# A change to a kernel

A Trainium2 kernel in Tile. Each change is traced through the code before it is run; then its result is given, and at the end why.

## The inputs

The reference program's inputs, by name, type and shape:

~~~text
x: float32 [32, 100, 256]
ctx_1024: float32 [32, 361, 256]
L0_attn_Wq: float32 [256, 256]
L0_attn_Wk: float32 [256, 256]
L0_attn_Wv: float32 [256, 256]
L0_attn_Wo: float32 [256, 256]
L0_xattn_Wq: float32 [256, 256]
L0_xattn_bq: float32 [256]
L0_xattn_Wk: float32 [256, 256]
L0_xattn_bk: float32 [256]
L0_xattn_Wv: float32 [256, 256]
L0_xattn_bv: float32 [256]
L0_xattn_Wo: float32 [256, 256]
L0_xattn_bo: float32 [256]
L0_ffn_norm_gamma: float32 [256]
L0_ffn_slot_norm_gamma: float32 [256]
L0_ffn_slot_embeds: float32 [8, 128, 256]
L0_ffn_w1: float32 [8, 256, 1024]
L0_ffn_b1: float32 [8, 1024]
L0_ffn_w2: float32 [8, 1024, 256]
L0_ffn_b2: float32 [8, 256]
~~~

## The kernel

This version passes the check below. Parts that the changes do not touch are left out, as marked.

~~~python
from contextlib import ExitStack
import concourse.bass as bass
import concourse.tile as tile
from concourse import mybir
from concourse.masks import make_causal_mask, make_identity
from concourse._compat import with_exitstack
F32 = mybir.dt.float32
AF = mybir.ActivationFunctionType
ALU = mybir.AluOpType
# ... lines 10 to 16 stand in the diff
LN_EPS = 1e-5
@with_exitstack
def decoder_layer(ctx: ExitStack, tc: tile.TileContext, a: dict, out: bass.AP):
    nc = tc.nc
    x, cx = a["x"], a["ctx_1024"]
    B, S, D = x.shape
    SK = cx.shape[1]
    NE, NS, _ = a["L0_ffn_slot_embeds"].shape
    HID = a["L0_ffn_w1"].shape[2]
    ND = D // P
    NHC = HID // P
# ... lines 28 to 33 stand in the diff
    HG = 4
    NQ = 4
    KC = [(k, min(P, SK - k)) for k in range(0, SK, P)]
    NKF = SK // P
    def pool(name, bufs, **kw):
        return ctx.enter_context(tc.tile_pool(name=name, bufs=bufs, **kw))
    const = pool("const", 1)
    stat = pool("stat", 4)
# ... lines 42 to 49 stand in the diff
            n *= d
        pe["t"] += COL * passes * n / share
    def matmul(out, lhsT, rhs, share=1, **kw):
        tc.keep_in_program_order(nc.tensor.matmul(out, lhsT=lhsT, rhs=rhs, **kw))
        spend(rhs, 2, share)
# ... lines 55 to 65 stand in the diff
    nc.gpsimd.memset(mhalf, -0.5)
    NB1 = NE * NHC
    NROW = NB1 + 4 * ND
    cols = const.tile([P, NROW], F32, name="cols")
    gg = const.tile([P, ND], F32, name="gg")
    snT = const.tile([P, ND, NE * NS], F32, name="snT")
    BQ, BK, NGM, SGM = NB1, NB1 + ND, NB1 + 2 * ND, NB1 + 3 * ND
    half = const.tile([P, 2], F32, name="half")
# ... lines 74 to 80 stand in the diff
    spad = const.tile([S, NH, 32], F32, name="spad")
    wT = {}
    raws = {}
    def padded(t):
# ... lines 85 to 104 stand in the diff
        raws[nm] = raw
    def turn_raw(nm):
        raw = raws.pop(nm)
        ps = bank(f"ps{nm}")
        pv = ps.rearrange("p (c o) -> p c o", c=ND)
        for oc in range(ND):
            for dc in range(ND):
                transpose(
                    pv[:, dc, oc * P : (oc + 1) * P], raw[:, oc, dc * P : (dc + 1) * P], ident
                )
        w = const.tile([P, ND, D], F32, name=f"wT{nm}")
        nc.vector.tensor_copy(w, pv)
        wT[nm] = w
# ... lines 118 to 127 stand in the diff
            (0, a["L0_ffn_b1"].rearrange("e (c p) -> (e c) p", p=P)),
            (NGM, a["L0_ffn_norm_gamma"].rearrange("(c p) -> c p", p=P)),
            (SGM, a["L0_ffn_slot_norm_gamma"].rearrange("(c p) -> c p", p=P)),
        ):
            nc.scalar.dma_start(out=rows[r0 : r0 + src.shape[0], :], in_=src)
        for nm in ("Wk", "Wq", "Wv", "Wo"):
            w = const.tile([P, ND, D], F32, name=f"xw{nm}")
# ... lines 135 to 140 left out
        se = wpool.tile([P, NE, D], F32, tag="w1", name="se")
# ... lines 142 to 146 left out
        for base, cm, step in ((0, 1, -DK), (DK - 1, -1, DK)):
# ... lines 148 to 159 left out
    def turn_rows(rows):
        ps = bank("ps_cols")
        transpose(ps[:, :NROW], rows, ident[:NROW, :NROW])
        nc.vector.tensor_copy(cols, ps[:, :NROW])
        nc.vector.tensor_tensor(
            gg, cols[:, NGM : NGM + ND], cols[:, SGM : SGM + ND], ALU.mult
        )
# ... lines 167 to 173 stand in the diff
        nc.gpsimd.tensor_tensor(rn, n2, mhalf[:, :NE], ALU.pow)
        for e in range(NE):
# ... lines 176 to 181 stand in the diff
                for e in range(e0, e0 + 4):
                    transpose(
                        ps[:, (e - e0) * NS : (e - e0 + 1) * NS],
                        se[:, e, dc * P : (dc + 1) * P],
                        ident,
                    )
                nc.vector.tensor_scalar(
# ... lines 189 to 298 stand in the diff
            hs = slice(t * HPC, (t + 1) * HPC)
            nc.vector.tensor_tensor(
                p[:, hs, :].rearrange("n (q h) k -> n q h k", q=2),
                sc[:S, 2 * t : 2 * t + 2, : HG * S].rearrange("n q (h k) -> n q h k", h=HG),
                causal.unsqueeze(1).unsqueeze(1).to_broadcast([S, 2, HG, S]),
                ALU.add,
            )
            nc.vector.tensor_reduce(nmax[:, hs], p[:, hs, :], axis=AX.X, op=ALU.max)
# ... lines 307 to 312 left out
        rinv = spool.tile([S, NH], F32, tag="rinv", name="rinv")
        nc.vector.reciprocal(
            rinv.rearrange("n (c q r) -> n q c r", q=NQ, r=2),
            sums.rearrange("n (q c r) -> n q c r", q=NQ, r=2),
        )
        return p, widened(rinv)
    def self_turn(p):
        pTs = []
        for q in range(NQ):
            ps = bank("ps_pT")
            for i in range(HG):
# ... lines 324 to 363 stand in the diff
                transpose(
                    ps[:, k0 : k0 + n], c_sb[:n, i, dc * P : (dc + 1) * P], ident[:n, :n]
# ... lines 366 to 374 stand in the diff
                matmul(
                    ps[:, :SK], lhsT=wT["xWk"][:, dc, oc * P : (oc + 1) * P], rhs=cT[:, dc, :],
                    start=(dc == 0), stop=(dc == ND - 1),
                )
            nc.scalar.activation(
# ... lines 380 to 387 stand in the diff
                matmul(
                    ps[:n, :D], lhsT=cT[:, dc, k0 : k0 + n], rhs=wT["xWv"][:, dc, :],
                    start=(dc == 0), stop=(dc == ND - 1),
# ... lines 391 to 418 stand in the diff
        nc.vector.tensor_reduce(m, sc[:S, :, :SK], axis=AX.X, op=ALU.max, negate=True)
        for q in range(NQ):
            nc.scalar.activation(
                p[:, q, :], sc[:S, q, :SK], AF.Exp, bias=nmax[:, c, q, r : r + 1],
                accum_out=sums[:, c, q, r : r + 1],
            )
        return p
# ... lines 426 to 437 stand in the diff
                nc.vector.tensor_copy(pT[:n], ps[:n, : HG * S])
            pTs.append(pT)
            yield after(0)
        return pTs
    def cross_values(c, halves, rb, oT):
        av = bank("ps_xav")
        for r, pTs in enumerate(halves):
            for ci, (k0, n) in enumerate(KC):
                for q in range(NQ):
                    matmul(
                        av[q * 32 : (q + 1) * 32, :S],
                        lhsT=vpad[:n, ci, c * HPC + 2 * q + r, :],
                        rhs=pTs[ci][:n, q * S : (q + 1) * S],
# ... lines 451 to 574 stand in the diff
        w2 = wpool.tile([P, NHC, D], F32, tag="w2", name="w2")
        nc.sync.dma_start(out=w2, in_=a["L0_ffn_w2"][e].rearrange("(c p) d -> p c d", p=P))
        b2 = wpool.tile([P, D], F32, tag="b2", name="b2", bufs=2)
# ... lines 578 to 607 stand in the diff
        for e in range(NE):
# ... lines 609 to 615 stand in the diff
            nc.vector.tensor_reduce(
                k.mx[:, e, :], ps[:, :nt].rearrange("m (b n) -> m b n", b=nb),
                axis=AX.X, op=ALU.max,
            )
            yield after(0)
# ... lines 621 to 663 stand in the diff
        dT = wk.tile([P, GM, S], F32, tag="dT", name="dT")[:, :nb]
        nc.vector.tensor_tensor(
            dT, lt3, k.mx[:, e, :].unsqueeze(2).to_broadcast([P, nb, S]), ALU.subtract
        )
        cT = wk.tile([P, NTM], F32, tag="cT", name="cT", bufs=3)[:, : k.nt]
        nc.gpsimd.tensor_tensor(cT, k.lt[e], k.nmB, ALU.add)
        nc.scalar.activation(dT, dT, AF.Exp)
# ... lines 671 to 673 left out
        ri = stat.tile([P, GM], F32, tag="ri", name="ri")[:, :nb]
        nc.vector.reciprocal(ri, sm)
        nc.gpsimd.tensor_tensor(dT, dT, ri.unsqueeze(2).to_broadcast([P, nb, S]), ALU.mult)
        yield after(6)
        pd = bank("pd")
        for b in range(nb):
            transpose(pd[:S, b * NS : (b + 1) * NS], dT[:, b, :], ident)
# ... lines 681 to 687 stand in the diff
                matmul(
                    sl[:, b * NS : (b + 1) * NS],
                    lhsT=k.xn[:, b, dc * P : (dc + 1) * P],
                    rhs=disp[:, b * NS : (b + 1) * NS],
                    start=True, stop=True,
                )
            nc.vector.tensor_scalar(
                slT[:, dc, :], sl[:, : nb * NS], cols[:, NGM + dc : NGM + dc + 1], None, ALU.mult
            )
# ... lines 697 to 702 stand in the diff
        n = k.nb * NS
        hT = []
        for hc in range(NHC):
            ph_ = ps_b.tile([P, GM * NS], F32, tag="big", name="ph")
            for dc in range(ND):
                matmul(
                    ph_[:, :n], lhsT=w1[:, dc, hc * P : (hc + 1) * P], rhs=slT[:, dc, :],
                    start=(dc == 0), stop=(dc == ND - 1),
# ... lines 711 to 717 stand in the diff
            hT.append(h)
            between(True)
        for b0 in range(0, k.nb, 2):
            m = min(2, k.nb - b0)
            po = ps_b.tile([P, 2, D], F32, tag="big", name="pe")
            for i in range(m):
                sl = slice((b0 + i) * NS, (b0 + i + 1) * NS)
# ... lines 725 to 734 left out
            def combine(b0=b0, m=m, eo=eo):
# ... lines 736 to 747 left out
                if e == NE - 1:
                    bs = slice(b0, b0 + m)
                    nc.sync.dma_start(
                        out=out[FIRST[g] + b0 : FIRST[g] + b0 + m].rearrange("b n d -> n b d"),
                        in_=xg[g][:, bs],
                    )
# ... lines 754 to 788 stand in the diff
        routing = None
        def clear(exps, first):
            if exps is None or SIZES[g] < GM:
                return True
            if first:
                return left[True] * col <= exps[0]
            return left[False] * 2 * COL * D + 2 >= exps[1] - 2
# ... lines 796 to 821 stand in the diff
_INS = [
    "x", "ctx_1024",
# ... lines 824 to 830 left out
def _rope_table(n):
    import numpy as np
    half = DK // 2
# ... lines 834 to 838 left out
    scale = np.float32(DK**-0.5)
# ... lines 840 to 863 left out
~~~

## The check

Each version is built for the chip and then run in the instruction-level simulator with its race detector on. The run must end, and the outputs must be finite and agree with the reference within bounds. A version can fail by a data race, a semaphore race, a deadlock, NaN or inf, wrong values, a read of memory that it has not written, or a refusal by the build. The simulator fills memory that was never written with NaN and refuses most reads of bytes that still belong to an earlier tile. Tile gives a tile its slot at its first write; tiles of one tag take their slots in the order in which the code first writes them, while other ready work may be reordered; a deadlock over slots is found when the kernel is built.

## Change 1, to the kernel above

~~~diff
--- before.py
+++ after.py
@@ -10,7 +10,7 @@
 AX = mybir.AxisListType
 PSUM = bass.MemoryType.PSUM
 P = 128
-SIZES = (1, 2, 2, 3, 4, 4, 4, 4, 4, 4)
+SIZES = (1, 3, 4, 4, 4, 4, 4, 4, 4)
 NH = 16
 DK = 16
 MASKED = -1e30
@@ -28,6 +28,7 @@
     NG = len(SIZES)
     assert sum(SIZES) == B
     FIRST = [sum(SIZES[:g]) for g in range(NG)]
+    WHERE = [(g, b) for g in range(NG) for b in range(SIZES[g])]
     GM = max(SIZES)
     NTM = GM * S
     HPC = P // DK
@@ -42,8 +43,17 @@
     ps_s = pool("ps_s", 1, space=PSUM)
     ps_m = pool("ps_m", 2, space=PSUM)
     ps_b = pool("ps_b", 2, space=PSUM)
+    xpool = pool("xpool", 3)
+    one = pool("one", 1)
+    two = pool("two", 2)
+    xpTp = pool("xpTp", 9)
+    spool = pool("spool", 2)
+    wpool = pool("expw", 1)
+    ltp = pool("ltp", 9)
+    ep = pool("ep", 2)
+    wk = pool("wk", 2)
     COL = 0.00084
-    pe = {"t": 0.0, "free": [0.0, 0.0]}
+    pe = {"t": 0.0, "free": [0.0, 0.0], "scores": 0.0, "stretch": 1.0}
     def spend(ap, passes, share):
         n = 1
         for d in ap.shape[1:]:
@@ -55,11 +65,40 @@
     def transpose(out, in_, identity):
         tc.keep_in_program_order(nc.tensor.transpose(out, in_, identity))
         spend(identity, 1, 1)
-    def bank(name, drain=2.2):
+    def bank(name, drain=2.4):
         pe["free"] = [pe["free"][1], max(pe["free"][0], pe["t"]) + drain]
         return ps_m.tile([P, 512], F32, tag="mm", name=name)
-    def after(us, exps=None):
-        return pe["t"] + us, exps
+    def after(us, when=None):
+        return pe["t"] + us * pe["stretch"], None, when
+    def scores_after(t, begin, end):
+        return max(t, pe["scores"]), (begin, end), None
+    def score_banks(name, held):
+        pe["scores"] = pe["t"] + held * pe["stretch"]
+        return ps_s.tile([P, NQ, 512], F32, tag="sc", name=name)
+    class Steps:
+        def __init__(self, it):
+            self.it, self.need, self.result = it, (0.0, None, None), None
+        def blocked(self):
+            return self.it is None or (self.need[2] is not None and not self.need[2]())
+        def time(self):
+            t = max(self.need[0], pe["free"][0])
+            return max(t, pe["scores"]) if self.need[1] else t
+        def fits(self):
+            return not self.blocked() and pe["t"] >= self.time()
+        def step(self):
+            try:
+                self.need = next(self.it)
+            except StopIteration as end:
+                self.it, self.result = None, end.value
+    def drive(goal, *others):
+        while goal.it:
+            open_ = [s for s in (goal, *others) if not s.blocked()]
+            ready = [s for s in open_ if s.fits()]
+            if ready:
+                ready[0].step()
+            else:
+                pe["t"] = min(s.time() for s in open_)
+        return goal.result
     ident = const.tile([P, P], F32, name="ident")
     make_identity(nc, ident)
     mhalf = const.tile([P, NE], F32, name="mhalf")
@@ -74,7 +113,7 @@
     qhalf = const.tile([P, 2], F32, name="qhalf")
     bvB = const.tile([P, D], F32, name="bvB")
     boB = const.tile([P, D], F32, name="boB")
-    rope = const.tile([P, 4, S], F32, name="rope")
+    rope = const.tile([P, 2, 2, S], F32, name="rope")
     causal = const.tile([S, S], F32, name="causal")
     ones = const.tile([S, P], F32, name="ones")
     vpad = const.tile([P, len(KC), NH, 32], F32, name="vpad")
@@ -85,20 +124,8 @@
         return t.rearrange("k (m r) (u d) -> k m (r u) d", r=2, d=DK)[:, :, 0::3, :]
     def pairs(t):
         return t.rearrange("k (m r d) -> k m r d", r=2, d=DK)
-    xpool = pool("xpool", 3)
-    tokp = pool("tokp", 3)
-    featp = pool("featp", 2)
-    headp = pool("headp", 1)
-    seqp = pool("seqp", 2)
-    w400 = pool("w400", 10)
-    spool = pool("spool", 2)
-    wpool = pool("expw", 1)
-    ltp = pool("ltp", 9)
-    ep = pool("ep", 2)
-    wk = pool("wk", 2)
-    xg = {}
     def load_raw(nm):
-        raw = wk.tile([P, ND, D], F32, tag="hT", name=f"raw{nm}", bufs=9)
+        raw = wk.tile([P, ND, D], F32, tag="hT", name=f"raw{nm}", bufs=NHC)
         nc.scalar.dma_start(
             out=raw, in_=a[f"L0_attn_{nm}"].rearrange("(c p) d -> p c d", p=P)
         )
@@ -118,10 +145,10 @@
     def load_constants():
         load_raw("Wk")
         load_raw("Wq")
-        nc.scalar.dma_start(out=rope, in_=a["rope"])
+        nc.scalar.dma_start(out=rope, in_=a["rope"].rearrange("p (m f) n -> p m f n", f=2))
         load_raw("Wv")
         load_raw("Wo")
-        rows = w400.tile([P, NTM], F32, tag="w", name="rows")[:NROW, :P]
+        rows = one.tile([P, P], F32, name="rows")[:NROW]
         for r0, src in (
             (BQ, a["L0_xattn_bq"].rearrange("(c p) -> c p", p=P)),
             (BK, a["L0_xattn_bk"].rearrange("(c p) -> c p", p=P)),
@@ -167,7 +194,7 @@
     def slots(se):
         n2 = stat.tile([P, NE], F32, name="n2", bufs=1)
         for e in range(NE):
-            sq = w400.tile([P, NTM], F32, tag="w", name="sq")
+            sq = xpTp.tile([P, HG * S], F32, tag="xpT", name="sq")
             nc.scalar.activation(sq[:, :D], se[:, e, :], AF.Square, accum_out=n2[:, e : e + 1])
         nc.vector.tensor_scalar(n2, n2, 1e-24, None, ALU.max)
         rn = stat.tile([P, NE], F32, name="rn", bufs=1)
@@ -176,6 +203,7 @@
             nc.vector.tensor_scalar(
                 se[:, e, :], se[:, e, :], rn[:, e : e + 1], float(D) ** 0.5, ALU.mult, ALU.mult
             )
+        yield after(10)
         for dc in range(ND):
             for e0 in range(0, NE, 4):
                 ps = bank("ps_sn")
@@ -189,110 +217,118 @@
                     snT[:, dc, e0 * NS : (e0 + 4) * NS], ps, gg[:, dc : dc + 1], None, ALU.mult
                 )
                 yield after(0)
+    xg = {}
     def load_x(g):
-        if g < NG:
+        if g < NG and g not in xg:
             t = xpool.tile([S, GM, D], F32, tag="x", name="x")[:, : SIZES[g]]
             nc.sync.dma_start(
                 out=t, in_=x[FIRST[g] : FIRST[g] + SIZES[g]].rearrange("b n d -> n b d")
             )
             xg[g] = t
-    def layer_stats(src, n, count):
-        st = stat.tile([n, GM, 6], F32, tag="bnst", name="bnst")
-        mv = stat.tile([n, GM, 2], F32, tag="bnmv", name="bnmv")[:, :count]
-        for i in range(count):
-            nc.vector.bn_stats(out=st[:, i, :], in_=src[:, i, :])
-            nc.vector.bn_aggr(out=mv[:, i, :], in_=st[:, i, :])
-        ve = stat.tile([n, GM], F32, tag="ve", name="ve")[:, :count]
-        nc.vector.tensor_scalar(ve, mv[:, :, 1], LN_EPS, None, ALU.add)
-        rstd = stat.tile([n, GM], F32, tag="rstd", name="rstd")[:, :count]
-        nc.gpsimd.tensor_tensor(rstd, ve, mhalf[:n, :count], ALU.pow)
+    def residual(b):
+        g, i = WHERE[b]
+        return xg[g][:, i, :]
+    def layer_stats(src):
+        st = stat.tile([S, 6], F32, tag="bnst", name="bnst")
+        nc.vector.bn_stats(out=st, in_=src)
+        mv = stat.tile([S, 2], F32, tag="bnmv", name="bnmv")
+        nc.vector.bn_aggr(out=mv, in_=st)
+        ve = stat.tile([S, 1], F32, tag="ve", name="ve")
+        nc.vector.tensor_scalar(ve, mv[:, 1:2], LN_EPS, None, ALU.add)
+        rstd = stat.tile([S, 1], F32, tag="rstd", name="rstd")
+        nc.gpsimd.tensor_tensor(rstd, ve, mhalf[:S, :1], ALU.pow)
         return mv, rstd
-    def transposed(xh):
-        nb = xh.shape[1]
-        xhT = featp.tile([P, ND, NTM], F32, tag="xhT", name="xhT")[:, :, : nb * S]
+    def layer_norm(b):
+        mv, rstd = layer_stats(residual(b))
+        xh = two.tile([S, D], F32, tag="xh", name="xh")
+        nc.vector.tensor_scalar(
+            xh, residual(b), mv[:, 0:1], rstd, ALU.subtract, ALU.mult
+        )
+        return xh
+    def transposed(xh, xhT):
+        ps = bank("ps_xhT")
         for dc in range(ND):
-            ps = bank("ps_xhT")
-            for b in range(nb):
-                transpose(
-                    ps[:, b * S : (b + 1) * S], xh[:, b, dc * P : (dc + 1) * P], ident[:S, :S]
-                )
-            nc.scalar.copy(xhT[:, dc, :], ps[:, : nb * S])
-            yield after(0)
+            transpose(
+                ps[:, dc * S : (dc + 1) * S], xh[:, dc * P : (dc + 1) * P], ident[:S, :S]
+            )
+        nc.scalar.copy(xhT, ps[:, : ND * S].rearrange("p (c n) -> p c n", c=ND))
+    def turned(b):
+        xh = layer_norm(b)
+        yield after(4)
+        xhT = two.tile([P, ND, S], F32, tag="xhT", name="xhT", bufs=3)
+        transposed(xh, xhT)
+        yield after(1.5)
         return xhT
-    def layer_norm(src):
-        nb = src.shape[1]
-        mv, rstd = layer_stats(src, S, nb)
-        xh = tokp.tile([S, GM, D], F32, tag="tok", name="xh")[:, :nb]
-        for b in range(nb):
-            nc.vector.tensor_scalar(
-                xh[:, b, :], src[:, b, :], mv[:, b, 0:1], rstd[:, b : b + 1],
-                ALU.subtract, ALU.mult,
-            )
-        return xh
     def widened(rinv):
         heads = rinv.shape[1]
-        wide = spool.tile([S, NH, DK], F32, tag="wide", name="wide")[:, :heads]
+        wide = two.tile([S, NH, DK], F32, tag="wide", name="wide")[:, :heads]
         nc.vector.tensor_copy(wide, rinv.unsqueeze(2).to_broadcast([S, heads, DK]))
         return wide.rearrange("n h d -> n (h d)")
     def spread(wide):
+        n = wide.shape[1] // P
         ps = bank("ps_rb")
-        transpose(ps[:, :S], wide, ident[:S, :S])
-        rb = spool.tile([P, S], F32, tag="rb", name="rb", bufs=3)
-        nc.scalar.copy(rb, ps[:, :S])
+        for c in range(n):
+            transpose(ps[:, c * S : (c + 1) * S], wide[:, c * P : (c + 1) * P], ident[:S, :S])
+        rb = two.tile([P, ND * S], F32, tag="rb", name="rb")[:, : n * S]
+        nc.scalar.copy(rb, ps[:, : n * S])
         return rb
-    def project_out(g, b, oT, w):
+    def project_out(b, oT, w):
         po = bank("ps_o")
         for dc in range(ND):
             matmul(
                 po[:S, :D], lhsT=oT[:, dc, :], rhs=w[:, dc, :],
                 start=(dc == 0), stop=(dc == ND - 1),
             )
-        nc.vector.tensor_tensor(xg[g][:, b, :], po[:S, :D], xg[g][:, b, :], ALU.add)
-    def by_sequence(t):
-        return t.rearrange("p (b n) -> p b n", n=S)
+        nc.vector.tensor_tensor(residual(b), po[:S, :D], residual(b), ALU.add)
     SWAP = [i ^ 1 for i in range(32)]
-    def rotated(nm, xhT, oc):
-        i = 0 if nm == "Wq" else 2
-        nt = xhT.shape[2]
+    def rotation(xhT):
         ps = bank("ps_qk")
-        for dc in range(ND):
-            matmul(
-                ps[:, :nt], lhsT=wT[nm][:, dc, oc * P : (oc + 1) * P], rhs=xhT[:, dc, :],
-                start=(dc == 0), stop=(dc == ND - 1),
-            )
-        t = w400.tile([P, NTM], F32, tag="w", name="ropet")[:, :nt]
-        u = w400.tile([P, NTM], F32, tag="w", name="ropeu")[:, :nt]
-        nc.vector.stream_shuffle(u, ps[:, :nt], SWAP)
-        nc.vector.tensor_tensor(
-            by_sequence(t), by_sequence(ps[:, :nt]),
-            rope[:, i, :].unsqueeze(1).to_broadcast([P, nt // S, S]), ALU.mult,
-        )
-        nc.gpsimd.tensor_tensor(
-            by_sequence(u), by_sequence(u),
-            rope[:, i + 1, :].unsqueeze(1).to_broadcast([P, nt // S, S]), ALU.mult,
-        )
-        return t, u
-    def self_v(b, xhT):
+        for m, nm in enumerate(("Wq", "Wk")):
+            for oc in range(ND):
+                at = (m * ND + oc) * S
+                for dc in range(ND):
+                    matmul(
+                        ps[:, at : at + S],
+                        lhsT=wT[nm][:, dc, oc * P : (oc + 1) * P], rhs=xhT[:, dc, :],
+                        start=(dc == 0), stop=(dc == ND - 1),
+                    )
+        def by(v):
+            return v.rearrange("p (m c n) -> p m c n", m=2, c=ND)
+        def table(f):
+            return rope[:, :, f, :].unsqueeze(2).to_broadcast([P, 2, ND, S])
+        n = 2 * ND * S
+        t = one.tile([P, n], F32, tag="ropet", name="ropet")
+        u = one.tile([P, n], F32, tag="ropeu", name="ropeu")
+        nc.vector.stream_shuffle(u, ps[:, :n], SWAP)
+        nc.vector.tensor_tensor(by(t), by(ps[:, :n]), table(0), ALU.mult)
+        nc.gpsimd.tensor_tensor(by(u), by(u), table(1), ALU.mult)
+        nc.gpsimd.tensor_tensor(t, t, u, ALU.add)
+        kT = one.tile([P, ND, 2, S], F32, tag="rotk", name="rotk")
+        for r in range(2):
+            nc.scalar.activation(
+                kT[:, :, r, :], by(t)[:, 1], AF.Copy, scale=half[:, r : r + 1]
+            )
+        return by(t)[:, 0], kT
+    def self_v(xhT):
         pv = bank("ps_v")
         for dc in range(ND):
             matmul(
-                pv[:S, :D], lhsT=xhT[:, dc, b * S : (b + 1) * S], rhs=wT["Wv"][:, dc, :],
+                pv[:S, :D], lhsT=xhT[:, dc, :], rhs=wT["Wv"][:, dc, :],
                 start=(dc == 0), stop=(dc == ND - 1),
             )
         nc.scalar.copy(padded(spad), pairs(pv[:S, :D]))
-    def self_scores(b, qT, kT):
-        tok = slice(b * S, (b + 1) * S)
-        p = seqp.tile([S, NH * S], F32, tag="p", name="p").rearrange("n (h k) -> n h k", h=NH)
+    def self_scores(qT, kT):
+        p = one.tile([S, NH, S], F32, tag="p", name="p")
         sums = spool.tile([S, NH], F32, tag="sums", name="sums")
         nmax = spool.tile([S, NH], F32, tag="nmax", name="nmax")
-        sc = ps_s.tile([P, NQ, 512], F32, tag="sc", name="sc")
+        sc = score_banks("sc", 4.5)
         for c in range(ND):
             for q in range(NQ):
                 rows_ = slice(q * 32, (q + 1) * 32)
                 matmul(
                     sc[:S, q, c * 2 * S : (c + 1) * 2 * S],
-                    lhsT=qT[rows_, c, tok],
-                    rhs=kT[rows_, c, :, tok],
+                    lhsT=qT[rows_, c, :],
+                    rhs=kT[rows_, c, :, :],
                     share=NQ, start=True, stop=True,
                 )
         for t in range(2):
@@ -324,40 +360,68 @@
                 transpose(
                     ps[:S, i * S : (i + 1) * S], p[:, q * HG + i, :], ident[:S, :S]
                 )
-            pT = w400.tile([P, HG * S], F32, tag="w", name="pT")
-            nc.scalar.copy(pT[:S], ps[:S, : HG * S])
+            pT = two.tile([S, HG * S], F32, tag="pT", name="pT", bufs=NQ)
+            nc.scalar.copy(pT, ps[:S, : HG * S])
             pTs.append(pT)
             yield after(0)
         return pTs
     def self_values(pTs, rb):
-        oT = spool.tile([P, ND, S], F32, tag="oT", name="oT")
+        av = bank("ps_av", 3.0)
         for c in range(ND):
-            av = bank("ps_av", 3.0)
             for r in range(2):
                 for q in range(NQ):
                     matmul(
-                        av[q * 32 : (q + 1) * 32, :S],
+                        av[q * 32 : (q + 1) * 32, c * S : (c + 1) * S],
                         lhsT=spad[:, c * HPC + 2 * q + r, :],
-                        rhs=pTs[q][:S, (2 * c + r) * S : (2 * c + r + 1) * S],
+                        rhs=pTs[q][:, (2 * c + r) * S : (2 * c + r + 1) * S],
                         share=NQ, start=(r == 0), stop=(r == 1),
                     )
-            nc.vector.tensor_tensor(oT[:, c, :], av[:, :S], rb[c], ALU.mult)
+        oT = one.tile([P, ND, S], F32, tag="oT", name="oT")
+        nc.vector.tensor_tensor(oT.rearrange("p c n -> p (c n)"), av[:, : ND * S], rb, ALU.mult)
+        return oT
+    selfed = set()
+    def self_attention(rows):
+        for b in range(B):
+            yield after(0, lambda: b <= state["crossed"] + 2 and WHERE[b][0] in xg)
+            if b == 0:
+                turn_raw("Wk")
+                turn_raw("Wq")
+            xhT = yield from turned(b)
+            qT, kT = rotation(xhT)
+            if b == 0:
+                turn_raw("Wv")
+                turn_rows(rows)
+                state["columns"] = True
+            rotated = after(7)[0]
             yield after(0)
-        return oT
+            self_v(xhT)
+            yield scores_after(rotated, 4.5, 8.5)
+            p, wide = self_scores(qT, kT)
+            if b == 0:
+                turn_raw("Wo")
+            yield after(9.5)
+            pTs = yield from self_turn(p)
+            yield after(0.5)
+            rb = spread(wide)
+            yield after(1.5)
+            oT = self_values(pTs, rb)
+            yield after(1.8)
+            project_out(b, oT, wT["Wo"])
+            selfed.add(b)
     ctxs = {}
-    def load_ctx(bb):
-        if bb < B and bb not in ctxs:
-            c_sb = seqp.tile([P, len(KC), D], F32, tag="ctx", name="ctx")
+    def load_ctx(b):
+        if b < B and b not in ctxs:
+            c_sb = two.tile([P, len(KC), D], F32, tag="ctx", name="ctx")
             nc.sync.dma_start(
-                out=c_sb[:, :NKF, :], in_=cx[bb, : NKF * P].rearrange("(c p) d -> p c d", p=P)
+                out=c_sb[:, :NKF, :], in_=cx[b, : NKF * P].rearrange("(c p) d -> p c d", p=P)
             )
             if SK > NKF * P:
-                nc.sync.dma_start(out=c_sb[: SK - NKF * P, NKF, :], in_=cx[bb, NKF * P :])
-            ctxs[bb] = c_sb
-    def context_turned(bb):
-        load_ctx(bb)
-        c_sb = ctxs.pop(bb)
-        cT = seqp.tile([P, ND, SK], F32, tag="ctxT", name="ctxT", bufs=1)
+                nc.sync.dma_start(out=c_sb[: SK - NKF * P, NKF, :], in_=cx[b, NKF * P :])
+            ctxs[b] = c_sb
+    def context(b):
+        load_ctx(b)
+        c_sb = ctxs.pop(b)
+        cT = one.tile([P, ND, SK], F32, tag="ctxT", name="ctxT")
         for dc in range(ND):
             ps = bank("ps_cT")
             for i, (k0, n) in enumerate(KC):
@@ -366,9 +430,9 @@
                 )
             nc.scalar.copy(cT[:, dc, :], ps[:, :SK])
             yield after(0)
-        return cT
-    def context_keys(cT):
-        kT = seqp.tile([P, ND, SK], F32, tag="kT", name="kT")
+        load_ctx(b + 1)
+        yield after(1, lambda: state["columns"])
+        kT = one.tile([P, ND, SK], F32, tag="kT", name="kT")
         for oc in range(ND):
             ps = bank("ps_kT")
             for dc in range(ND):
@@ -380,8 +444,6 @@
                 kT[:, oc, :], ps[:, :SK], AF.Identity, bias=cols[:, BK + oc : BK + oc + 1]
             )
             yield after(0)
-        return kT
-    def context_values(cT):
         for i, (k0, n) in enumerate(KC):
             ps = bank("ps_xv")
             for dc in range(ND):
@@ -391,28 +453,31 @@
                 )
             nc.vector.tensor_tensor(padded(vpad[:n, i]), pairs(ps[:n, :D]), pairs(bvB[:n]), ALU.add)
             yield after(0)
-    def cross_q(xhT, oc, qT):
-        ps = bank("ps_xq")
-        nt = xhT.shape[2]
-        for dc in range(ND):
-            matmul(
-                ps[:, :nt], lhsT=wT["xWq"][:, dc, oc * P : (oc + 1) * P], rhs=xhT[:, dc, :],
-                start=(dc == 0), stop=(dc == ND - 1),
-            )
-        for r in range(2):
-            nc.vector.tensor_scalar(
-                qT[:, oc, r, :], ps[:, :nt], cols[:, BQ + oc : BQ + oc + 1],
-                qhalf[:, r : r + 1], ALU.add, ALU.mult,
-            )
-    def cross_scores(b, c, r, kT, qT, nmax, sums):
-        p = seqp.tile([S, NH * S], F32, tag="p", name="xp")[:, : NQ * SK].rearrange(
-            "n (q k) -> n q k", q=NQ
-        )
-        sc = ps_s.tile([P, NQ, 512], F32, tag="sc", name="xsc")
+        return kT
+    def cross_q(xhT):
+        qT = one.tile([P, ND, 2, S], F32, tag="xqT", name="xqT")
+        ps = bank("ps_xq", 2.8)
+        for oc in range(ND):
+            for dc in range(ND):
+                matmul(
+                    ps[:, oc * S : (oc + 1) * S],
+                    lhsT=wT["xWq"][:, dc, oc * P : (oc + 1) * P], rhs=xhT[:, dc, :],
+                    start=(dc == 0), stop=(dc == ND - 1),
+                )
+        for oc in range(ND):
+            for r in range(2):
+                nc.vector.tensor_scalar(
+                    qT[:, oc, r, :], ps[:, oc * S : (oc + 1) * S],
+                    cols[:, BQ + oc : BQ + oc + 1], qhalf[:, r : r + 1], ALU.add, ALU.mult,
+                )
+        return qT
+    def cross_scores(c, r, kT, qT, nmax, sums):
+        p = two.tile([S, NQ, SK], F32, tag="xp", name="xp")
+        sc = score_banks("xsc", 6.5)
         for q in range(NQ):
             rows_ = slice(q * 32, (q + 1) * 32)
             matmul(
-                sc[:S, q, :SK], lhsT=qT[rows_, c, r, b * S : (b + 1) * S], rhs=kT[rows_, c, :],
+                sc[:S, q, :SK], lhsT=qT[rows_, c, r, :], rhs=kT[rows_, c, :],
                 share=NQ, start=True, stop=True,
             )
         m = nmax[:, c, :, r]
@@ -426,12 +491,12 @@
     def cross_turn(p):
         pTs = []
         for ci, (k0, n) in enumerate(KC):
-            ps = bank("ps_xpT", 2.6)
+            ps = bank("ps_xpT", 2.8)
             for q in range(NQ):
                 transpose(
                     ps[:n, q * S : (q + 1) * S], p[:, q, k0 : k0 + n], ident[:S, :S]
                 )
-            pT = w400.tile([P, HG * S], F32, tag="w", name="xpT")
+            pT = xpTp.tile([P, HG * S], F32, tag="xpT", name="xpT")
             if ci == 1:
                 nc.scalar.copy(pT[:n], ps[:n, : HG * S])
             else:
@@ -451,124 +516,45 @@
                         share=NQ, start=(r == 0 and ci == 0), stop=(r == 1 and ci == len(KC) - 1),
                     )
         nc.vector.tensor_tensor(oT[:, c, :], av[:, :S], rb, ALU.mult)
-    def attention(g):
-        nb, nt = SIZES[g], SIZES[g] * S
-        xh = layer_norm(xg[g])
-        load_ctx(FIRST[g])
-        if g == 0:
-            turn_raw("Wk")
-            turn_raw("Wq")
-        yield after(2 + 1.5 * nb)
-        xhT = yield from transposed(xh)
-        yield after(1.5)
-        qT = headp.tile([P, ND, NTM], F32, tag="rotq", name="rotq")[:, :, :nt]
-        kT = headp.tile([P, ND, 2, NTM], F32, tag="masked", name="rotk")[:, :, :, :nt]
-        for oc in range(ND):
-            for nm in ("Wk", "Wq"):
-                t, u = rotated(nm, xhT, oc)
-                if nm == "Wq":
-                    nc.gpsimd.tensor_tensor(qT[:, oc, :], t, u, ALU.add)
-                else:
-                    nc.gpsimd.tensor_tensor(t, t, u, ALU.add)
-                    for r in range(2):
-                        nc.scalar.activation(
-                            kT[:, oc, r, :], t, AF.Copy, scale=half[:, r : r + 1]
-                        )
-                yield after(0)
-        rotation = pe["t"] + 2 + 2 * nb
-        if g == 0:
-            turn_raw("Wv")
-            turn_rows(rows)
-        cT = yield from context_turned(FIRST[g])
-        if nb > 1:
-            load_ctx(FIRST[g] + 1)
-        yield after(1.5)
-        keys = {0: (yield from context_keys(cT))}
-        yield from context_values(cT)
-        again = rotation
-        turned = None
-        for s in range(nb + 1):
-            if s < nb:
-                yield max(again, pe["t"]), (4.5, 8.5)
-                p, wide = self_scores(s, qT, kT)
-                again = pe["t"] + 9
-                yield after(0)
-            if g == 0 and s == 0:
-                turn_raw("Wo")
-                yield from slots(se)
-            if s > 0:
-                self_v(s - 1, xhT)
-                yield max(turned[2], pe["t"]), None
-                pTs = yield from self_turn(turned[0])
-                yield after(1)
-                rb = [spread(turned[1][:, c * P : (c + 1) * P]) for c in range(ND)]
-                yield after(1.2)
-                valued = yield from self_values(pTs, rb)
-                yield after(1.8)
-                project_out(g, s - 1, valued, wT["Wo"])
-                yield after(0)
-            if s < nb:
-                turned = p, wide, pe["t"] + 9.5
-        yield after(1.5)
-        xh = layer_norm(xg[g])
-        nc.gpsimd.tensor_tensor(
-            xg[g], xg[g], boB[:S].unsqueeze(1).to_broadcast([S, nb, D]), ALU.add
-        )
-        yield after(2 + 1.5 * nb)
-        xhT = yield from transposed(xh)
-        yield after(1.5)
-        qT = headp.tile([P, ND, 2, NTM], F32, tag="masked", name="xqT")[:, :, :, :nt]
-        for oc in range(ND):
-            cross_q(xhT, oc, qT)
-            yield after(0)
-        quads = [(b, c, r) for b in range(nb) for c in range(ND) for r in range(2)]
-        nmax, sums, oT = {}, {}, {}
-        again = pe["t"] + 2.5
-        scored = first_half = None
+    def cross_attention(b):
+        kT = yield from context(b)
+        yield after(0, lambda: b in selfed)
+        yield after(1.2)
+        xh_steps = turned(b)
+        need = next(xh_steps)
+        nc.gpsimd.tensor_tensor(residual(b), residual(b), boB[:S], ALU.add)
+        yield need
+        xhT = yield from xh_steps
+        qT = cross_q(xhT)
+        again = after(2.2)[0]
+        nmax = spool.tile([S, ND, NQ, 2], F32, tag="xnmax", name="xnmax")
+        sums = spool.tile([S, ND, NQ, 2], F32, tag="xsums", name="xsums")
+        oT = one.tile([P, ND, S], F32, tag="xoT", name="xoT")
+        quads = [(c, r) for c in range(ND) for r in range(2)]
+        halves = []
         for i in range(len(quads) + 1):
             if i < len(quads):
-                b, c, r = quads[i]
-                if (c, r) == (0, 0):
-                    nmax[b] = spool.tile([S, ND, NQ, 2], F32, tag="nmax", name="xnmax")
-                    sums[b] = spool.tile([S, ND, NQ, 2], F32, tag="sums", name="xsums")
-                yield max(again, pe["t"]), (2.3, 5.5)
-                p = cross_scores(b, c, r, keys[b], qT, nmax[b], sums[b])
-                again = pe["t"] + 6.5
-                yield after(0)
+                yield scores_after(again, 2.3, 5.5)
+                p = cross_scores(*quads[i], kT, qT, nmax, sums)
+                again = pe["scores"]
             if i > 0:
-                b, c, r = quads[i - 1]
-                yield max(scored[1], pe["t"]), None
-                pTs = yield from cross_turn(scored[0])
-                if r == 0:
-                    first_half = pTs
-                    if c == 1 and b + 1 < nb:
-                        cT = yield from context_turned(FIRST[g] + b + 1)
-                        if b + 2 < nb:
-                            load_ctx(FIRST[g] + b + 2)
-                        yield after(1.5)
-                        keys[b + 1] = yield from context_keys(cT)
-                else:
-                    rinv = spool.tile([S, HPC], F32, tag="rinv", name="xrinv")
-                    nc.vector.reciprocal(rinv, sums[b][:, c].rearrange("n q r -> n (q r)"))
+                yield max(before[1], pe["t"]), None, None
+                halves.append((yield from cross_turn(before[0])))
+                c, r = quads[i - 1]
+                if r == 1:
+                    rinv = spool.tile([S, HPC], F32, tag="xrinv", name="xrinv")
+                    nc.vector.reciprocal(rinv, sums[:, c].rearrange("n q r -> n (q r)"))
                     wide = widened(rinv)
                     yield after(1)
                     rb = spread(wide)
                     yield after(1.2)
-                    if c == 0:
-                        oT[b] = spool.tile([P, ND, S], F32, tag="oT", name="xoT")
-                    cross_values(c, (first_half, pTs), rb, oT[b])
-                    if c == 1:
-                        done = pe["t"] + 2
-                        if b + 1 < nb:
-                            yield after(0)
-                            yield from context_values(cT)
-                        yield max(done, pe["t"]), None
-                        project_out(g, b, oT.pop(b), wT["xWo"])
-                    yield after(0)
+                    cross_values(c, halves, rb, oT)
+                    halves = []
             if i < len(quads):
-                scored = p, again
-        yield after(1.5)
-        yield from prepare(g)
+                before = p, again
+        yield after(1.8)
+        project_out(b, oT, wT["xWo"])
+        state["crossed"] = b
     def load_expert(e):
         w1 = wpool.tile([P, ND, HID], F32, tag="w1", name="w1")
         nc.sync.dma_start(out=w1, in_=a["L0_ffn_w1"][e].rearrange("(c p) h -> p c h", p=P))
@@ -578,30 +564,38 @@
         nc.sync.dma_start(out=b2, in_=a["L0_ffn_b2"][e].partition_broadcast(P))
         return w1, w2, b2
     class Group:
-        pass
+        def __init__(self, g):
+            self.nb, self.nt = SIZES[g], SIZES[g] * S
+            self.xn = ep.tile([S, GM, D], F32, tag="xn", name="xn")[:, : self.nb]
+            self.xnT = one.tile([P, ND, NTM], F32, tag="xnT", name="xnT")[:, :, : self.nt]
     groups = {}
-    def prepare(g):
-        k = groups[g] = Group()
-        nb, nt = SIZES[g], SIZES[g] * S
-        k.nb, k.nt = nb, nt
-        mv, rstd = layer_stats(xg[g], S, nb)
-        q = stat.tile([S, GM], F32, tag="q", name="q")[:, :nb]
-        nc.vector.tensor_scalar(q, mv[:, :, 1], float(D), None, ALU.mult)
+    def tokens(k, i, b):
+        mv, rstd = layer_stats(residual(b))
+        q = stat.tile([S, 1], F32, tag="q", name="q")
+        nc.vector.tensor_scalar(q, mv[:, 1:2], float(D), None, ALU.mult)
         nc.vector.tensor_tensor(q, q, rstd, ALU.mult)
         nc.vector.tensor_tensor(q, q, rstd, ALU.mult)
         nc.vector.tensor_scalar(q, q, 1e-24, None, ALU.max)
-        r = stat.tile([S, GM], F32, tag="r", name="r")[:, :nb]
-        nc.gpsimd.tensor_tensor(r, q, mhalf[:S, :nb], ALU.pow)
+        r = stat.tile([S, 1], F32, tag="r", name="r")
+        nc.gpsimd.tensor_tensor(r, q, mhalf[:S, :1], ALU.pow)
         nc.vector.tensor_scalar(r, r, float(D) ** 0.5, None, ALU.mult)
         nc.vector.tensor_tensor(r, r, rstd, ALU.mult)
-        k.xn = tokp.tile([S, GM, D], F32, tag="tok", name="xn")[:, :nb]
-        for b in range(nb):
-            nc.vector.tensor_scalar(
-                k.xn[:, b, :], xg[g][:, b, :], mv[:, b, 0:1], r[:, b : b + 1],
-                ALU.subtract, ALU.mult,
-            )
-        yield after(4 + 1.5 * nb)
-        xnT = yield from transposed(k.xn)
+        nc.vector.tensor_scalar(
+            k.xn[:, i, :], residual(b), mv[:, 0:1], r, ALU.subtract, ALU.mult
+        )
+    def prepare(g):
+        k = Group(g)
+        nb, nt = k.nb, k.nt
+        def turn_tokens(i):
+            transposed(k.xn[:, i, :], k.xnT[:, :, i * S : (i + 1) * S])
+        for i in range(nb):
+            yield from cross_attention(FIRST[g] + i)
+            yield after(0)
+            tokens(k, i, FIRST[g] + i)
+            if i > 0:
+                turn_tokens(i - 1)
+        yield after(7, lambda: state["slots"].it is None and state["routed"] >= NE - 1)
+        turn_tokens(nb - 1)
         yield after(1.5)
         k.lt = [ltp.tile([P, NTM], F32, tag="lt", name="lt")[:, :nt] for _ in range(NE)]
         k.mx = ep.tile([P, NE, GM], F32, tag="mx", name="mx")[:, :, :nb]
@@ -609,7 +603,7 @@
             ps = bank("ps_lt")
             for dc in range(ND):
                 matmul(
-                    ps[:, :nt], lhsT=snT[:, dc, e * NS : (e + 1) * NS], rhs=xnT[:, dc, :],
+                    ps[:, :nt], lhsT=snT[:, dc, e * NS : (e + 1) * NS], rhs=k.xnT[:, dc, :],
                     start=(dc == 0), stop=(dc == ND - 1),
                 )
             nc.scalar.copy(k.lt[e], ps[:, :nt])
@@ -621,43 +615,38 @@
         nm = stat.tile([S, GM], F32, tag="cnm", name="cnm")[:, :nb]
         cs = stat.tile([S, GM], F32, tag="cs", name="cs")[:, :nb]
         diag = wk.tile([S, GM, S], F32, tag="diag", name="diag", bufs=1)[:, :nb]
-        again = pe["t"] + 1.5
+        turned_ = after(1.5)[0]
         for b0 in range(0, nb, 2):
             m = min(2, nb - b0)
-            yield max(again, pe["t"]), (2.5, 6)
-            ps = ps_s.tile([P, NQ, 512], F32, tag="sc", name="ps_l").rearrange(
-                "n (b h) s -> n b (h s)", b=2
-            )
+            yield scores_after(turned_, 2.8, 6)
+            ps = score_banks("ps_l", 6.5).rearrange("n (b h) s -> n b (h s)", b=2)
             for i in range(m):
                 for e in range(NE):
                     transpose(
                         ps[:S, i, e * NS : (e + 1) * NS],
                         k.lt[e][:, (b0 + i) * S : (b0 + i + 1) * S], ident,
                     )
-                yield after(0)
             nc.vector.tensor_reduce(
                 nm[:, b0 : b0 + m], ps[:S, :m], axis=AX.X, op=ALU.max, negate=True
             )
             for i in range(m):
                 b = b0 + i
-                ex = wk.tile([S, NE * NS], F32, tag="ex", name="ex", bufs=1)
                 nc.scalar.activation(
-                    ex, ps[:S, i], AF.Exp, bias=nm[:, b : b + 1], accum_out=cs[:, b : b + 1]
+                    ps[:S, i], ps[:S, i], AF.Exp, bias=nm[:, b : b + 1], accum_out=cs[:, b : b + 1]
                 )
                 nc.vector.tensor_scalar(
                     diag[:, b, :], ident[:S, :S], nm[:, b : b + 1], None, ALU.mult
                 )
-            again = pe["t"] + 6
-        yield max(again, pe["t"]), None
+        yield after(3.5)
         k.ci = ep.tile([S, GM], F32, tag="cinv", name="cinv")[:, :nb]
         nc.vector.reciprocal(k.ci, cs)
         ps = bank("ps_nm")
         matmul(
             ps[:, :nt], lhsT=ones, rhs=diag.rearrange("k b n -> k (b n)"), start=True, stop=True
         )
-        k.nmB = ep.tile([P, NTM], F32, tag="nmB", name="nmB")[:, :nt]
+        k.nmB = one.tile([P, NTM], F32, tag="nmB", name="nmB", bufs=2)[:, :nt]
         nc.scalar.copy(k.nmB, ps[:, :nt])
-        yield after(1)
+        groups[g] = k
     def route(k, e):
         nb = k.nb
         lt3 = k.lt[e].rearrange("m (b n) -> m b n", b=nb)
@@ -681,7 +670,7 @@
         disp = wk.tile([S, GM * NS], F32, tag="disp", name="disp", bufs=1)[:, : nb * NS]
         nc.vector.tensor_copy(disp, pd[:S, : nb * NS])
         yield after(2)
-        slT = wk.tile([P, ND, GM * NS], F32, tag="slT", name="slT")[:, :, : nb * NS]
+        slT = wk.tile([P, ND, GM * NS], F32, tag="slT", name="slT", bufs=1)[:, :, : nb * NS]
         for dc in range(ND):
             sl = bank("sl")
             for b in range(nb):
@@ -697,6 +686,7 @@
             if dc + 1 < ND:
                 yield after(0)
         return slT, cT
+    late = []
     def run_expert(g, e, w, slT, cT, between):
         w1, w2, b2 = w
         k = groups[g]
@@ -711,7 +701,7 @@
                 )
                 if dc + 1 < ND:
                     between(True)
-            h = wk.tile([P, GM * NS], F32, tag="hT", name="hT", bufs=9)
+            h = wk.tile([P, GM * NS], F32, tag="hT", name="hT", bufs=NHC)
             nc.scalar.activation(
                 h[:, :n], ph_[:, :n], AF.Gelu, bias=cols[:, e * NHC + hc : e * NHC + hc + 1]
             )
@@ -754,35 +744,24 @@
             while late:
                 late.pop(0)[1]()
             late.append((pe["t"] + 1.5, combine))
-    class Steps:
-        def __init__(self, it):
-            self.it, self.need, self.result = it, (0.0, None), None
-        def step(self):
-            try:
-                self.need = next(self.it)
-            except StopIteration as end:
-                self.it, self.result = None, end.value
-        def finish(self):
-            while self.it:
-                self.step()
-            return self.result
-    def fits(need):
-        return pe["t"] >= max(need, pe["free"][0])
-    late = []
     load_x(0)
     rows, se = load_constants()
     make_constants()
     load_ctx(0)
-    Steps(attention(0)).finish()
     load_x(1)
+    state = {"crossed": -1, "slots": Steps(slots(se)), "routed": NE, "columns": False}
+    own = Steps(self_attention(rows))
+    drive(Steps(prepare(0)), own, state["slots"])
     w = load_expert(0)
-    ready = Steps(route(groups[0], 0)).finish()
+    ready = drive(Steps(route(groups[0], 0)))
     todo = [(g, e) for g in range(NG) for e in range(NE)]
     steps = None
     for i, (g, e) in enumerate(todo):
         if e == 0:
             load_x(g + 2)
-            steps = Steps(attention(g + 1) if g + 1 < NG else iter(()))
+            state["routed"] = 0
+            steps = Steps(prepare(g + 1) if g + 1 < NG else iter(()))
+            pe["stretch"] = 1.2 if SIZES[g] == GM else 1.0
         nxt = todo[i + 1] if i + 1 < len(todo) else None
         col = COL * SIZES[g] * NS * 2
         left = {True: ND * NHC, False: NHC * SIZES[g]}
@@ -796,26 +775,27 @@
         def between(first):
             nonlocal routing
             left[first] -= 1
-            if late and fits(late[0][0]):
+            if late and pe["t"] >= max(late[0][0], pe["free"][0]):
                 late.pop(0)[1]()
             if not first and nxt is not None:
                 if routing is None and left[False] <= NHC * SIZES[g] - 4:
                     if nxt[1] == 0 and steps.it and left[False] <= NHC * SIZES[g] // 2:
-                        steps.finish()
+                        drive(steps, own)
                     if nxt[1] > 0 or not steps.it:
                         routing = Steps(route(groups[nxt[0]], nxt[1]))
                         routing.step()
-                if routing and routing.it and (fits(routing.need[0]) or left[False] < 3):
+                        state["routed"] = nxt[1]
+                elif routing and routing.it and (routing.fits() or left[False] < 3):
                     routing.step()
-            for _ in range(2):
-                if steps.it is None or not fits(steps.need[0]):
-                    break
-                if not clear(steps.need[1], first):
-                    break
-                steps.step()
+            budget = 1 if SIZES[g] == GM else 2
+            for s in (steps, own):
+                while budget and s.fits() and clear(s.need[1], first):
+                    t = pe["t"]
+                    s.step()
+                    budget -= pe["t"] > t
         run_expert(g, e, w, *ready, between)
         if nxt is not None:
-            ready = routing.finish()
+            ready = drive(routing)
             w = load_expert(nxt[1])
     while late:
         late.pop(0)[1]()
~~~

### Trace

1. Hunks in order.
   - `SIZES` goes from ten groups to nine.
   - `WHERE` maps a batch to (group, index).
   - New pools: `one`, `two`, `xpTp`; `tokp`, `featp`, `headp`, `seqp`, `w400` go.
   - `Steps` and `drive` gain a third field, a condition.
   - `rope` becomes `[P,2,2,S]`; `rows` moves to `one`; `hT` gets `bufs=NHC`.
   - `sq` moves to tag `xpT`; `slots` gains `yield after(10)`.
   - Norms, rotation, `spread` and `self_values` work per batch, with both channel halves in one bank.
   - `self_attention` and `cross_attention` become separate generators. `prepare` drives the cross part. Routing exps go in place in PSUM. `slT` has one buffer.

2. Sizes. 1+3+7*4 = 32 and the old 1+2+2+3+6*4 = 32, so the assert holds. Broadcast and packing widths imply S = 100 (`HG*S` within 512) and ND = 2.

3. `rope`. The old indices were Wq 0,1 and Wk 2,3. `(m f)` with f=2 gives m=0 → 0,1 and m=1 → 2,3. `rotation` enumerates `("Wq","Wk")`, so the tables match. Its bank takes 2*2*100 = 400 columns, at most 512. The broadcast operand has three free dims, the form the `causal` add also has. GpSimd reads only `t`, `u` and `rope` in SBUF; the PSUM reads are on VectorE.

4. Does packing several groups in one bank lose partial sums? In `rotation`, each group runs dc=0 with start and then dc=1 before the next group starts. The Trainium skill's PSUM page says a first matmul clears bits, not data, so finished columns stay. In `self_values`, c=0 runs r=0 on four quadrants, then r=1, and only then c=1 starts. Bits are per quadrant, so q=1's start leaves q=0's partial alone. `cross_q` closes each `oc` likewise. No sum is lost.

5. Does `slots` read `gg` before `turn_rows` writes it? Nothing in `slots` tests `state["columns"]`, so the host clock decides.
   - `drive(prepare(0), own, slots)`: the goal turns two context banks and `free[0]` becomes 2.4. At t=2.4 it blocks on `columns`.
   - own is next: its condition 0 <= -1+2 holds; it turns Wk and Wq (t about 3.3) and yields until about 7.3.
   - slots takes its first step at about 4.8 and asks for about 14.8.
   - own transposes at 7.3, rotates at about 8.9, ends near 10.3, turns Wv, then runs `turn_rows(rows)` near 11.

   The snT part comes at 14.8 or later. The order of tracing is fixed by host arithmetic, so `gg` is written first, with several microseconds of margin. `context` reads `cols[:, BK...]` only behind the `columns` condition.

6. Other first reads. `wT["Wv"]` is set before `self_v`. `turn_raw("Wo")` follows the first `self_scores` and precedes `project_out`. `state` is assigned before any generator runs. `xg` is tested by `WHERE[b][0] in xg`; `load_x(1)` precedes the first drive, so b=1 is present.

7. Can `drive` find nothing open? The goal blocks on `b in selfed` with b = crossed+1. own is then at a batch no later than b, which meets `b <= crossed + 2`, and its group is loaded. If the goal blocks on slots, slots is among the others. On `routed`: in expert 7, routing of expert 7 was created during expert 6 and set `routed` to 7, so the condition holds. No empty `min` arises. Every yield carries three fields, `yield need` included.

8. Slots of `lt`: nine buffers. Group g+1 needs eight. Its writes are behind `routed >= NE-1`, set after the first `route` step of expert 7, which reads `k.lt[7]` into `dT` and `cT` before `yield after(6)`. All old `lt` readers are thus traced earlier. `xn` has two: group g+2's is written after group g's last route. `nmB` has two and the same life. `xnT` has one, and its logit reads end in the same `prepare`.

9. `slT` with one buffer: the next route starts only when `not first`, after all `ND*NHC` matmuls that read the current `slT`. `hT` with NHC: an expert's second phase reads all tiles before the next expert writes; the raws use four and are turned before expert 0. Neither forms a cycle.

10. Tags shared by the two generators. `xh` (2), `wide` (2) and `rb` (2) each have at most one live tile per generator; `xhT` has three for two. own's `wide` lives across `self_turn` while the cross part may write two of its own, one after the other. The second finds the first one's slot free, since a slot comes from a free pool at first write. `pT` has four for own alone. `xpT` holds two halves; `cross_values` is traced before the next turn, and with up to four chunks that is eight of nine. `p`, `rotk`, `ropet`, `oT` belong to own alone; `kT`, `ctxT`, `xqT`, `xoT` to the cross part alone. `ctx` has two, with b+1 loaded after b is read.

11. `x` slots: `load_x(g+2)` reuses group g-1's slot while a late combine may be pending. Can own reach g+2 first? At that point crossed is the last batch of g, so own reaches at most the second batch of g+1, which has at least three. The combine is popped in the following `between` calls, before anything on TensorE depends on the new load. No cycle.

12. Residual order: self output, then `selfed`, then norm, then `boB` added after `layer_norm` has read, then cross output. This is the old order per batch. `tokens` follows `project_out`.

13. The in-place Exp on `ps[:S, i]` writes fp32 to PSUM from ScalarE, which the PSUM page permits. The negated max over `ps[:S, :m]` is traced first, so it sees the logits. Only `cs` is used afterwards. Banks are 4+2+2 = 8.

14. Space: the large old pools (`tokp`, `headp`, `w400`, doubled `p` and `kT`) are replaced by smaller per-batch tiles, with `xpTp` and `xp` the main additions. The sum falls.

15. The riskiest new access is `slots` reading `gg`, closed by `yield after(10)` against `turn_rows` near 11 µs on the host clock. Next is the interleaved use of `wide`, closed by slot assignment at first write. No fault was found, so the forecast is a pass, with some doubt left over the left-out lines.

Verdict before the run: it passes the check (chance of passing: 85 in 100).

### Result

The version passed the check.

## Why change 1 passed

A near version read memory that it had not written, or went out of bounds:

~~~text
RuntimeError: Attempt to read data for sbuf tensor cols_104 (id: 8) accessed memory that's uninitialized
~~~

From that version to this one:

~~~diff
--- before.py
+++ after.py
@@ -392,4 +392,5 @@
                 turn_raw("Wv")
                 turn_rows(rows)
+                state["columns"] = True
             rotated = after(7)[0]
             yield after(0)
@@ -431,5 +432,5 @@
             yield after(0)
         load_ctx(b + 1)
-        yield after(1)
+        yield after(1, lambda: state["columns"])
         kT = one.tile([P, ND, SK], F32, tag="kT", name="kT")
         for oc in range(ND):
@@ -749,5 +750,5 @@
     load_ctx(0)
     load_x(1)
-    state = {"crossed": -1, "slots": Steps(slots(se)), "routed": NE}
+    state = {"crossed": -1, "slots": Steps(slots(se)), "routed": NE, "columns": False}
     own = Steps(self_attention(rows))
     drive(Steps(prepare(0)), own, state["slots"])
~~~

Tile orders a read behind a write only if the write is traced first, and here a host clock decides which generator is traced next. The closest call is `bias=cols[:, BK + oc : BK + oc + 1]` in `context`. Its only writer is `nc.vector.tensor_copy(cols, ps[:, :NROW])` in `turn_rows`, which another generator, `self_attention`, calls.

The near version had plain `yield after(1)` there. By the code's clock `context` stops at t = 2.4 and asks for 3.4. `self_attention` turns Wk and Wq, which raises `pe["free"][0]` to 4.8, and then waits until about 7.3. So the key activation is traced from about 4.8 on, while `turn_rows` comes at about 10.7 in this version and no earlier in the near one, where `context` goes first whenever both are ready. No writer existed yet, and the message reports exactly this: a read of `cols_104` in uninitialized memory. It names no instruction, but the three differing hunks only add the flag, set it after `turn_rows(rows)` and test it before the keys.

In this version `blocked()` keeps `context` out of `open_` until `state["columns"]` is True, so the writer is always traced first. The rule comes from the code and the message. Another reader across generators, `gg` in `slots`, has no flag; `yield after(10)` puts it at about 14.8 or later.

On a chip. No chip run of this version is shown, and a pass in the simulator leaves that open.

The trace in hindsight. Step 5 decided it: it placed the `cols` read in `context` behind the `columns` condition. Its clock recounts correctly: 2.4, about 3.3, 7.3, 8.9, 10.3, and 14.8 for `slots`. Step 1 has one slip without effect on the verdict: it says that `drive` gains a third field, but the diff adds `drive` whole. Step 15, however, ranks `gg` as riskiest, while the near version's failing read was of `cols`; step 5 gave that one a single sentence. Step 2's S = 100 and ND = 2 were inferred, `HG*S` within 512 alone not fixing S. The four chunks of step 10 are likewise assumed: `ctx_1024` [32, 361, 256] gives three. Steps 10 and 14 rested on a slot rule and a space estimate without a byte sum; the pass settles both for the build and simulator only.

To carry over. When one routine is split into generators interleaved by a host clock, list each tile written in one and read in another, and check that a condition, or failing that a computed time, forces the writer to be traced first.
